# A change to a kernel

A Trainium2 kernel in Tile. Each change is traced through the code before it is run; then its result is given, and at the end why.

## The inputs

From the reference program:

~~~python
kernel_name = 'mk_adaln_d2_jaxref_r4_15f364'
~~~

The reference program's inputs, by name, type and shape:

~~~text
L0_attn_x: float32 [2, 1024, 512]
L0_attn_Wk: float32 [64, 512]
L0_attn_Wv: float32 [64, 512]
L0_attn_Wq: float32 [64, 512]
L0_attn_Wa_w: float32 [64, 512]
L0_attn_Wa_b: float32 [64]
L0_attn_lam: float32 [64]
L0_attn_norm_w: float32 [64]
L0_attn_Wo: float32 [512, 64]
L0_ffn_w_gate_up: float32 [4096, 512]
L0_ffn_w_proj: float32 [512, 2048]
L0_c: float32 [2, 512]
L0_wmod: float32 [512, 3072]
L1_attn_time_decay: float32 [512]
L1_attn_time_first: float32 [512]
L1_attn_time_mix_key: float32 [1, 1, 512]
L1_attn_time_mix_value: float32 [1, 1, 512]
L1_attn_time_mix_receptance: float32 [1, 1, 512]
L1_attn_Wk: float32 [512, 512]
L1_attn_Wv: float32 [512, 512]
L1_attn_Wr: float32 [512, 512]
L1_attn_Wo: float32 [512, 512]
L1_ffn_wq_gate: int32 [1408, 512]
L1_ffn_s_gate: float32 [1408]
L1_ffn_wq_up: int32 [1408, 512]
L1_ffn_s_up: float32 [1408]
L1_ffn_wq_down: int32 [512, 1408]
L1_ffn_s_down: float32 [512]
L1_c: float32 [2, 512]
L1_wmod: float32 [512, 3072]
~~~

## The kernel

This version passes the check below. Parts that the changes do not touch are left out, as marked.

~~~python
from contextlib import ExitStack
import concourse.bass as bass
import concourse.tile as tile
from concourse import mybir
from concourse.masks import make_identity
from concourse._compat import with_exitstack
F32 = mybir.dt.float32
BF16 = mybir.dt.bfloat16
F32R = mybir.dt.float32r
I32 = mybir.dt.int32
AF = mybir.ActivationFunctionType
ALU = mybir.AluOpType
PSUM = bass.MemoryType.PSUM
P = 128
B, S, D = 2, 1024, 512
ND = D // P
TT = 64
NC = S // TT
GT = 2
NG = NC // GT
GROUPS = ((0, 2), (2, 2), (4, 2), (6, 2), (8, 2), (10, 2), (12, 2), (14, 2))
GM = max(n for _, n in GROUPS)
TG = GT * TT
NTOK = GT * P
GF = 4
NTF = GF * P
LAG = 2
DS = 64
LEVELS = (1, 2, 4, 8, 16, 32)
# ... lines 30 to 33 left out
DH = D // 2
MC = 64
LN_EPS = 1e-5
F32_EPS = 1.1920928955078125e-07
@with_exitstack
def block_pair_kernel(ctx: ExitStack, tc: tile.TileContext, a: dict, out: bass.AP):
    nc = tc.nc
    def pool(stack, name, bufs=1, **kw):
        return stack.enter_context(tc.tile_pool(name=name, bufs=bufs, **kw))
    const = pool(ctx, "const")
    xpool = pool(ctx, "xpool")
    small = pool(ctx, "small", bufs=3)
    wts = pool(ctx, "wts")
    w0 = pool(ctx, "w0")
    qp = pool(ctx, "qp", bufs=2)
    def ct(shape, name, dt=F32, p=None):
        return (p or const).tile(shape, dt, tag=name, name=name)
    ident = ct([P, P], "ident")
    make_identity(nc, ident)
    bones = ct([P, P], "bones")
    nc.vector.memset(bones, 0.0)
    nc.vector.memset(bones[0:64, 0:64], 1.0)
    nc.vector.memset(bones[64:128, 64:128], 1.0)
    bcols = bones[:, 0:P:TT]
    bones_h = ct([P, P], "bones_h", BF16)
    nc.vector.tensor_copy(bones_h, bones)
    pick = ct([P, P], "pick")
    nc.vector.tensor_copy(
        pick.rearrange("p (b t) -> p b t", b=B),
        (ident[:, 0:B]).unsqueeze(2).to_broadcast([P, B, TT]),
    )
    pick2 = ident[:, MC:MC + B].unsqueeze(2).to_broadcast([P, B, TT])
    nc.vector.tensor_tensor(
        pick.rearrange("p (b t) -> p b t", b=B), pick.rearrange("p (b t) -> p b t", b=B),
# ... lines 68 to 70 left out
    nc.vector.memset(ones, 1.0)
    mhalf = ct([P, 1], "mhalf")
    nc.vector.memset(mhalf, -0.5)
    eps = {}
    for key, val in (("ln", LN_EPS), ("rms_y", 1e-6), ("rms_h", F32_EPS)):
        eps[key] = ct([P, 1], f"eps_{key}")
        nc.vector.memset(eps[key], val)
    xs = ct([P, NC, D], "xs", p=xpool)
    x = [xs[:, c] for c in range(NC)]
    def load_x(c0, c1):
        for b in range(B):
            nc.sync.dma_start(
                xs[b * TT:(b + 1) * TT, c0:c1, :],
                a["x"][b, c0 * TT:c1 * TT, :].rearrange("(c t) n -> t c n", t=TT),
            )
    def small_vec(src, name, cols):
        t = ct([P, cols], name)
        nc.sync.dma_start(t, src.rearrange("(c p) -> p c", p=P))
        return t
    def twice(src, name):
        t = ct([P, 1], name)
        for b in range(B):
            nc.sync.dma_start(t[b * DS:(b + 1) * DS, :], src.unsqueeze(1))
        return t
    def cond(layer):
        cT = ct([P, ND, B], f"cT{layer}")
        nc.sync.dma_start(cT, a[f"c{layer}"].rearrange("(k p) b -> p k b", p=P))
        sc = ct([P, ND, B], f"sc{layer}")
        nc.scalar.activation(sc, cT, AF.Sigmoid)
        scp = ct([P, ND, MC], f"scp{layer}")
        nc.vector.memset(scp, 0.0)
        nc.vector.tensor_mul(scp[:, :, 0:B], sc, cT)
        return scp
    def load_wmod(wmp, layer, i, eng):
        halves = []
        for s in range(2):
            wm = wmp.tile([P, ND, DH], F32, tag="wm", name=f"wm{layer}_{i}_{s}", bufs=3)
            c0 = i * D + s * DH
            eng.dma_start(
                wm, a[f"wmod{layer}"][:, c0:c0 + DH].rearrange("(k p) n -> p k n", p=P)
            )
            halves.append(wm)
        return halves
    def mod_rows(wm, psp, tag, scp, name, tmp):
        ps = psp.tile([P, D], F32, tag=tag, name=f"ps_{name}")
        for s in range(2):
            for k in range(ND):
                r = k % 2 * MC
                nc.tensor.matmul(
                    ps[r:r + MC, s * DH:(s + 1) * DH], scp[:, k, :], wm[s][:, k, :],
                    start=(k < 2), stop=(k >= 2),
                )
        rows = tmp.tile([P, D], F32, tag="mrow", name=f"mrow_{name}")
        nc.scalar.copy(rows, ps)
        return rows
    def mod_cols(rows, psp, tag, name, plus_one):
        ps = psp.tile([P, ND, B], F32, tag=tag, name=f"pc_{name}")
        for d in range(ND):
            nc.tensor.matmul(
                ps[:, d, :], rows[:, d * P:(d + 1) * P], pick[:, 0:P:TT], start=True, stop=True
            )
        t = ct([P, ND * B], name)
        nc.vector.tensor_scalar_add(t, ps.rearrange("p d b -> p (d b)"), 1.0 if plus_one else 0.0)
        return t
    def mod_gate(rows, psp, tag, name, p):
        ps = psp.tile([P, D], F32, tag=tag, name=f"pg_{name}")
        nc.tensor.matmul(ps, pick, rows, start=True, stop=True)
        g = ct([P, D], name, p=p)
        mag = work.tile([P, D], F32, tag="mag", name=f"mag_{name}")
        nc.scalar.activation(mag, ps, AF.Abs)
        nc.vector.tensor_scalar_max(mag, mag, 0.25)
        nc.vector.tensor_scalar(g, ps, 0.0, 2.0, ALU.is_ge, ALU.mult)
        nc.vector.scalar_tensor_tensor(g, g, 1.0, mag, ALU.subtract, ALU.mult)
        return g
    def norm_tokens(g, tile_of, name):
        mv = small.tile([P, GF, 2], F32, tag="mvf", name=f"mv_{name}")
        for j in range(GF):
            st = small.tile([P, 6], F32, tag="st", name=f"st_{name}_{j}")
            nc.vector.bn_stats(st, x[GF * g + j])
            nc.vector.bn_aggr(mv[:, j, :], st)
        rstd = rsqrt(mv[:, :, 1], 1.0, "ln", GF, name)
        xns = []
        for j in range(GF):
            xn = tile_of(j)
            nc.vector.tensor_scalar(
                xn, x[GF * g + j], mv[:, j, 0:1], rstd[:, j:j + 1], ALU.subtract, ALU.mult
            )
            xns.append(xn)
        return xns
    def modulated(xns, pt_of, ht_of, layer, parts, name):
        for d in range(ND):
            pt = pt_of([P, GF, B, TT], f"pt_{name}_{d}")
            for j in range(GF):
                nc.tensor.transpose(
                    pt[:, j].rearrange("p b t -> p (b t)"), xns[j][:, d * P:(d + 1) * P], ident
                )
            if len(parts) == 1:
                htv = parts[0][:, d]
                ht = htv.rearrange("p (j b t) -> p j b t", j=GF, b=B)
            else:
                ht = ht_of([P, GF, B, TT], f"ht_{name}_{d}")
                htv = ht.rearrange("p j b t -> p (j b t)")
            for b in range(B):
                k = d * B + b
                nc.scalar.activation(
                    ht[:, :, b], pt[:, :, b], AF.Identity,
                    scale=mods[f"cb{layer}"][:, k:k + 1], bias=mods[f"sb{layer}"][:, k:k + 1],
                )
            if len(parts) == 2:
                hh, hl = parts
                nc.scalar.copy(hh[:, d], htv)
                eng = nc.vector if d % 2 else nc.gpsimd
                eng.tensor_tensor(hl[:, d], htv, hh[:, d].bitcast(F32), ALU.subtract)
    def residual(c, po, rs, gate, name):
        t = work.tile([P, D], F32, tag="res", name=f"res_{name}_{c}")
        if rs is None:
            nc.vector.tensor_tensor(t, po, gate, ALU.mult)
        else:
            nc.vector.scalar_tensor_tensor(t, po, rs, gate, ALU.mult, ALU.mult)
        nc.gpsimd.tensor_tensor(x[c], x[c], t, ALU.subtract if name == "w" else ALU.add)
    def rsqrt(src, count, key, n, name):
        r = small.tile([P, n], F32, tag=f"irms_{key}", name=f"rs_{name}")
        nc.vector.tensor_scalar(r, src, 1.0 / count, eps[key], ALU.mult, ALU.add)
        nc.gpsimd.tensor_tensor(r, r, mhalf.to_broadcast([P, n]), ALU.pow)
        return r
    mods = {}
    with ExitStack() as la:
        wgu = [
            wts.tile([P, ND, 2, 4 * P], F32R, tag=f"wa{s}", name=f"wgu{s}") for s in range(4)
# ... lines 200 to 203 left out
        w0a = pool(sp, "w0a")
        wkqa = ct([P, ND, 4, DS], "wkqa", p=w0a)
        wo = ct([P, D], "wo", p=w0a)
        lane = ct([P, 1], "lane", I32, p=w0a)
        nc.gpsimd.iota(lane, pattern=[[0, 1]], base=0, channel_multiplier=1)
        nc.vector.tensor_single_scalar(lane, lane, TT - 1, ALU.bitwise_and)
        cols = ct([P, TT], "cols", I32, p=w0a)
        nc.gpsimd.iota(cols, pattern=[[1, TT]], base=0, channel_multiplier=0)
        masks = {}
        for n, h in enumerate(LEVELS):
# ... lines 214 to 217 left out
            nc.vector.tensor_single_scalar(m, m, 1, ALU.logical_shift_left)
            nc.vector.tensor_tensor(m, m, lh.to_broadcast([P, TT // 2]), ALU.is_equal)
            masks[h] = m
        mdiag = ct([P, TT], "mdiag", I32, p=w0a)
        nc.vector.tensor_tensor(mdiag, cols, lane.to_broadcast([P, TT]), ALU.is_equal)
        ps_p = pool(sp, "ps_p", bufs=2, space=PSUM)
        ps_g = pool(sp, "ps_g", bufs=1, space=PSUM)
        ps_u = pool(sp, "ps_u", bufs=2, space=PSUM)
        ps_c = pool(sp, "ps_c", bufs=1, space=PSUM)
        ps_o = pool(sp, "ps_o", bufs=1, space=PSUM)
        ps_q = pool(sp, "ps_q", bufs=1, space=PSUM)
        proj = work = pool(sp, "proj", bufs=1)
        pair = pool(sp, "pair", bufs=1)
        scan = pool(sp, "scan", bufs=2)
        step = pool(sp, "step", bufs=2)
        gms = [ct([P, GM * 3, TT], f"gm{z}", p=w0a) for z in range(2)]
        for gm in gms:
            nc.gpsimd.memset(gm, 0.0)
        eye = ct([P, TT], "eye", p=w0a)
        nc.vector.tensor_tensor(eye, ident[:, 0:TT], ident[:, TT:P], ALU.add)
        def both(to, weights, moving, start=True, stop=True, **kw):
            for b in range(B):
                rows = slice(b * DS, (b + 1) * DS)
                nc.tensor.matmul(
                    to[rows], weights[rows], moving[rows], start=start, stop=stop, **kw
                )
        def project(g):
            c0, n = GROUPS[g]
            mv = small.tile([P, n, 2], F32, tag="mv", name=f"mv_a_{g}")
            for j in range(n):
                st = small.tile([P, 6], F32, tag="st", name=f"st_a_{g}_{j}")
                nc.vector.bn_stats(st, x[c0 + j])
                nc.vector.bn_aggr(mv[:, j, :], st)
            rstd = rsqrt(mv[:, :, 1], 1.0, "ln", n, f"a_{g}")
            off = small.tile([P, n], F32, tag="off", name=f"off_a_{g}")
            nc.vector.scalar_tensor_tensor(off, mv[:, :, 0], -1.0, rstd, ALU.mult, ALU.mult)
            xns = []
            for j in range(n):
                xn = work.tile([P, D], F32, tag="xn", name=f"xn_a_{g}_{j}", bufs=2)
                nc.scalar.activation(
                    xn, x[c0 + j], AF.Identity, scale=rstd[:, j:j + 1], bias=off[:, j:j + 1]
                )
                xns.append(xn)
            hT = proj.tile([P, ND, n, B, TT], F32, tag="hT", name=f"hTa_{g}")
            de = 4 // n
            for d0 in range(0, ND, de):
                pt = ps_p.tile([P, de, n, B, TT], F32, tag="pp", name=f"pt_a_{g}_{d0}")
                for e in range(de):
                    d = d0 + e
                    for j in range(n):
                        nc.tensor.transpose(
                            pt[:, e, j].rearrange("p b t -> p (b t)"),
                            xns[j][:, d * P:(d + 1) * P], ident,
                        )
                    for b in range(B):
                        k = d * B + b
                        nc.scalar.activation(
                            hT[:, d, :, b], pt[:, e, :, b], AF.Identity,
                            scale=mods["ca0"][:, k:k + 1], bias=mods["sa0"][:, k:k + 1],
                        )
            pk = ps_p.tile([P, 2, n * TT], F32, tag="pp", name=f"pk_{g}")
            pa = ps_p.tile([P, n * TT], F32, tag="pp", name=f"pa_{g}")
            for i in range(3):
                to = pk[:, i, :] if i < 2 else pa
                for d in range(ND):
                    for b in range(B):
                        nc.tensor.matmul(
                            to[b * DS:(b + 1) * DS, :].rearrange("p (j t) -> p j t", j=n),
                            wkqa[:, d, i, :], hT[:, d, :, b],
                            start=(d == 0), stop=(d == ND - 1),
                        )
            sq = proj.tile([P, 2, n * TT], F32, tag="kqsq", name=f"kqsq_{g}")
            nc.scalar.activation(sq, pk, AF.Square)
            al = proj.tile([P, n * TT], F32, tag="al", name=f"al_{g}", bufs=2)
            nc.scalar.activation(al, pa, AF.Tanh, scale=0.5, bias=wab)
            nc.scalar.activation(al, al, AF.Exp, scale=clog, bias=clog)
            pv = ps_p.tile([P, n, DS], F32, tag="pp", name=f"pv_{g}")
            for j in range(n):
                for d in range(ND):
                    nc.tensor.matmul(
                        pv[:, j, :], hT[:, d, j].rearrange("p b t -> p (b t)"), wkqa[:, d, 3, :],
                        start=(d == 0), stop=(d == ND - 1),
                    )
            v = scan.tile([P, n, DS], F32, tag="v", name=f"v_{g}", bufs=3)
            nc.scalar.copy(v, pv)
            m = n // 2
            pn = ps_p.tile([P, m, 2, B], F32, tag="pp", name=f"pn_{g}")
            for z in range(m):
                for i in range(2):
                    nc.tensor.matmul(
                        pn[:, z, i, :], sq[:, i, z * P:(z + 1) * P], bcols, start=True, stop=True
                    )
            rt = small.tile([P, m * 2 * B], F32, tag="rt", name=f"rt_{g}")
            nc.vector.tensor_scalar_max(rt, pn.rearrange("p z i b -> p (z i b)"), 1e-24)
            nc.gpsimd.tensor_tensor(rt, rt, mhalf.to_broadcast([P, m * 2 * B]), ALU.pow)
            rb = proj.tile([P, m * 2 * B, DS], F32, tag="rb", name=f"rb_{g}")
            nc.scalar.copy(rb, rt.unsqueeze(2).to_broadcast([P, m * 2 * B, DS]))
            pr = ps_p.tile([P, 2, n * TT], F32, tag="pp", name=f"pr_{g}")
            for z in range(m):
                for i in range(2):
                    k = (2 * z + i) * B
                    nc.tensor.matmul(
                        pr[:, i, z * P:(z + 1) * P],
                        rb[:, k:k + B, :].rearrange("p b d -> p (b d)"), ident,
                        start=True, stop=True,
                    )
            rn = proj.tile([P, 2, n * TT], F32, tag="rn", name=f"rn_{g}")
            nc.scalar.copy(rn, pr)
            kqr = proj.tile([P, 3, n * TT], F32, tag="kqr", name=f"kqr_{g}", bufs=3)
            nc.vector.tensor_tensor(kqr[:, 0:2], pk, rn, ALU.mult)
            nc.vector.tensor_tensor(kqr[:, 2], kqr[:, 1], al, ALU.mult)
            return kqr, al, v
        def pairs(g, kqr, al, v):
            n = GROUPS[g][1]
            gm = gms[g % 2][:, 0:3 * n]
            kqv = kqr.rearrange("p i (j t) -> p i j t", j=n)
            gmv = gm.rearrange("p (j i) t -> p j i t", j=n)
            kl = pair.tile([P, n, TT], F32, tag="kl", name=f"kl_{g}", bufs=2)
            klf = kl.rearrange("p j t -> p (j t)")
            nc.vector.scalar_tensor_tensor(
                klf, al, 1.0, kqr[:, 0], ALU.subtract, ALU.mult
            )
            pd = ps_g.tile([P, n, TT], F32, tag="pg", name=f"pd_{g}")
            for j in range(n):
                both(pd[:, j], kl[:, j], kqv[:, 1, j])
            nc.vector.copy_predicated(
                gmv[:, :, 2, :], mdiag.unsqueeze(1).to_broadcast([P, n, TT]), pd
            )
            tot = al
            for h in LEVELS:
                nb = TT // (2 * h)
                ps = ps_g.tile([P, n, 3, TT // 2], F32, tag="pg", name=f"pg_{g}_{h}")
                right = kqr.rearrange("p i (n two h) -> p i n two h", two=2, h=h)[:, :, :, 1, :]
                for j in range(n):
                    both(
# ... lines 353 to 355 left out
                nc.vector.copy_predicated(
                    gm.rearrange("p i (n two h) -> p i n two h", two=2, h=h)[:, :, :, 1, :],
                    masks[h].rearrange("p (n h) -> p n h", h=h).unsqueeze(1).to_broadcast(
                        [P, n * 3, nb, h]
                    ),
# ... lines 361 to 364 left out
                nc.vector.tensor_tensor(
                    left, left, tv[:, :, 1].unsqueeze(2).to_broadcast([P, n * nb, h]), ALU.mult
                )
                nc.vector.tensor_tensor(
                    right, right,
                    tv[:, :, 0].unsqueeze(1).unsqueeze(3).to_broadcast([P, 3, n * nb, h]),
                    ALU.mult,
                )
                nxt = pair.tile([P, n * nb], F32, tag=f"tot{h}", name=f"tot_{g}_{h}")
                nc.vector.tensor_tensor(nxt, tv[:, :, 0], tv[:, :, 1], ALU.mult)
                tot = nxt
            atot = scan.tile([P, n], F32, tag="atot", name=f"atot_{g}")
            nc.vector.tensor_copy(atot, tot)
            pe = ps_g.tile([P, n, 2, TT], F32, tag="pg", name=f"pe_{g}")
# ... lines 379 to 381 left out
            kem = scan.tile([P, n, 2, TT], F32, tag="kem", name=f"kem_{g}")
            nc.scalar.copy(kem, pe)
            im = pair.tile([P, n, TT], F32, tag="im", name=f"im_{g}")
            nc.gpsimd.tensor_tensor(
                im, gmv[:, :, 0], eye.unsqueeze(1).to_broadcast([P, n, TT]), ALU.add
            )
            pm2 = ps_g.tile([P, n, TT], F32, tag="pg", name=f"pm2_{g}")
            for j in range(n):
                both(pm2[:, j], gmv[:, j, 0], kem[:, j, 1])
            m2 = pair.tile([P, n, TT], F32, tag="m2", name=f"m2_{g}")
            nc.scalar.copy(m2, pm2)
            pse = ps_g.tile([P, n, TT], F32, tag="pg", name=f"pse_{g}")
            for j in range(n):
                both(pse[:, j], m2[:, j], im[:, j])
            inv = scan.tile([P, n, TT], F32, tag="inv", name=f"inv_{g}")
# ... lines 397 to 399 left out
        def surprise(pe, name):
            t = "_t" if name[-1] == "t" else ""
            sq = step.tile([P, DS], F32, tag=f"sq{t}", name=f"sq_{name}")
            err = step.tile([P, 1], F32, tag=f"err{t}", name=f"err_{name}")
            th = step.tile([P, 1], F32, tag=f"th{t}", name=f"th_{name}")
            nc.scalar.activation(sq, pe, AF.Square, accum_out=err)
            nc.scalar.activation(th, err, AF.Tanh, scale=0.5 / (1.0 + 1e-6))
            return th
        def twice_residual(pu, th, w, name):
            z = "_t" if name[-1] == "t" else ""
            t = step.tile([P, DS], F32, tag=f"rt{z}", name=f"rt_{name}")
            nc.vector.scalar_tensor_tensor(t, w, -2.0, pu, ALU.mult, ALU.add)
            r = step.tile([P, DS], F32, tag=f"r{z}", name=f"r_{name}")
            nc.vector.scalar_tensor_tensor(r, pu, th, t, ALU.mult, ALU.add)
            return r
        def chunk_in(j, ops, name):
            gbv, kqd, kem, inv, atot, v = ops
            h = state[0]
            be = ps_u.tile([P, 2, DS], F32, tag="u", name=f"u_{name}")
            nc.tensor.matmul(
                be, ident, v[:, j].unsqueeze(1).to_broadcast([P, 2, DS]), start=True, stop=True
            )
            for i in range(2):
                both(be[:, i], kqd[:, i, j], h, start=False, skip_group_check=True)
            return be[:, 0], be[:, 1]
        def chunk_out(j, ops, w, yT, ysq, name):
            gbv, kqd, kem, inv, atot, v = ops
            h = state[0]
            ph = ps_c.tile([P, DS], F32, tag="c", name=f"ph_{name}")
            both(ph, kem[:, j, 0], w)
            hn = step.tile([P, DS], F32, tag="h", name=f"h_{name}")
            nc.vector.scalar_tensor_tensor(hn, h, atot[:, j:j + 1], ph, ALU.mult, ALU.add)
            state[0] = hn
            py = ps_o.tile([P, TT], F32, tag="o", name=f"py_{name}")
            both(py, h, kqd[:, 2, j], stop=False)
            both(py, w, gbv[:, j, 2], start=False)
            nc.scalar.copy(yT[:, j % GT, :], py)
            nc.scalar.activation(ysq[:, j % GT, :], py, AF.Square)
        miss = ct([P, NC], "miss", p=w0a)
        size = ct([P, NC], "size", p=w0a)
        def delta_chunk(c, j, ops, yT, ysq):
            gbv, kqd, kem, inv, atot, v = ops
            pu, pe = chunk_in(j, ops, f"{c}")
            b0 = step.tile([P, DS], F32, tag="b0", name=f"b0_{c}")
            nc.vector.tensor_copy(b0, pu)
            pw = ps_c.tile([P, DS], F32, tag="c", name=f"pw_{c}")
            both(pw, inv[:, j], b0)
            wa = step.tile([P, DS], F32, tag="wa", name=f"wa_{c}")
            nc.vector.tensor_copy(wa, pw)
            for o, i in ((pe, 1), (pu, 0)):
                both(o, gbv[:, j, i], wa, start=False, skip_group_check=True)
            r = twice_residual(pu, surprise(pe, f"{c}"), wa, f"{c}")
            pd = ps_c.tile([P, DS], F32, tag="c", name=f"pd_{c}")
            both(pd, inv[:, j], r)
            w = step.tile([P, DS], F32, tag="w", name=f"w_{c}")
            nc.vector.scalar_tensor_tensor(w, pd, 0.5, wa, ALU.mult, ALU.add)
            dw = step.tile([P, DS], F32, tag="dw", name=f"dw_{c}")
            nc.scalar.mul(dw, pd, 0.5)
            chunk_out(j, ops, w, yT, ysq, f"{c}")
            for o, i in ((pe, 1), (pu, 0)):
                both(o, gbv[:, j, i], dw, start=False, skip_group_check=True)
            r = twice_residual(pu, surprise(pe, f"{c}_t"), w, f"{c}_t")
            for t, to in ((r, miss), (w, size)):
                sq = step.tile([P, DS], F32, tag="sq_t", name=f"sq_{c}_{to.name}")
                nc.scalar.activation(sq, t, AF.Square, accum_out=to[:, c:c + 1])
        def general_chunk(c, j, ops, yT, ysq, gp):
            gbv, kqd, kem, inv, atot, v = ops
            pu, pe = chunk_in(j, ops, f"{c}_g")
            be0 = gp.tile([P, 2, DS], F32, tag="b0", name=f"b0_{c}_g")
            w = gp.tile([P, DS], F32, tag="w", name=f"w_{c}_g")
# ... lines 470 to 472 left out
            with tc.For_i(0, TT):
                be = ps_u.tile([P, 2, DS], F32, tag="u", name=f"u_{c}_s")
                nc.tensor.matmul(be, ident, be0, start=True, stop=True)
                pu, pe = be[:, 0], be[:, 1]
                for i in range(2):
                    both(be[:, i], gbv[:, j, i], w, start=False, skip_group_check=True)
                r = twice_residual(pu, surprise(pe, f"{c}_s"), w, f"{c}_s")
                pd = ps_c.tile([P, DS], F32, tag="c", name=f"pd_{c}_s")
                both(pd, inv[:, j], r)
                nc.vector.scalar_tensor_tensor(w, pd, 0.5, w, ALU.mult, ALU.add)
            chunk_out(j, ops, w, yT, ysq, f"{c}_g")
        def attention_out(g, yT, ysq, name):
            pss = ps_o.tile([P, GT], F32, tag="o", name=f"pssy_{name}")
            for j in range(GT):
                both(pss[:, j:j + 1], ysq[:, j], ones)
            r = rsqrt(pss, DS, "rms_y", GT, f"y_{name}")
            for j in range(GT):
                po = ps_o.tile([P, D], F32, tag="o", name=f"poa_{name}_{j}")
                both(po, yT[:, j], wo)
                residual(GT * g + j, po, r[:, j:j + 1], mods["ga0"], "a")
        def scan_all(chunk, p, name):
            h = p.tile([P, DS], F32, tag="h", name=f"h_init{name}")
            nc.vector.memset(h, 0.0)
            state[0] = h
            ops = pairs(0, *project(0))
            modulation(1)
            ahead = project(1)
            for g, (c0, n) in enumerate(GROUPS):
                outs = []
                for c in range(c0, c0 + n):
                    if c % GT == 0:
                        z = c // GT
                        yT = scan.tile([P, GT, TT], F32, tag="yT", name=f"yT_{z}{name}", bufs=4)
                        ysq = scan.tile([P, GT, TT], F32, tag="ysq", name=f"ysq_{z}{name}", bufs=4)
                        outs.append((z, yT, ysq))
                    chunk(c, c - c0, ops, yT, ysq)
                if g + 1 < len(GROUPS):
                    ops = pairs(g + 1, *ahead)
                for z, yT, ysq in outs:
                    attention_out(z, yT, ysq, f"{z}{name}")
                if g + 2 < len(GROUPS):
                    ahead = project(g + 2)
                modulation(n)
                quantize(2 * n)
        load_x(0, GT)
        for key, i, eng in (("sa0", 0, nc.sync), ("ca0", 1, nc.scalar)):
            rows = mod_rows(load_wmod(wmp, 0, i, eng), ps_p, "pp", sc0, key, w0a)
            mods[key] = mod_cols(rows, ps_p, "pp", key, key == "ca0")
        for i, n in enumerate(("wk", "wq", "wa", "wv")):
            nc.sync.dma_start(wkqa[:, :, i, :], a[n].rearrange("(k p) n -> p k n", p=P))
        wab = twice(a["wa_b"], "wab")
        nc.vector.tensor_scalar_mul(wab, wab, 0.5)
        clog = twice(a["lam"], "clog")
        nc.scalar.activation(clog, clog, AF.Exp, scale=-1.0)
        nc.vector.tensor_scalar_add(clog, clog, 1.0)
        nc.vector.reciprocal(clog, clog)
# ... lines 529 to 532 left out
        for b in range(B):
            nc.sync.dma_start(wo[b * DS:(b + 1) * DS, :], a["wo0"])
        nc.vector.tensor_scalar(wo, wo, nw, -1.0, ALU.mult, ALU.mult)
        load_x(GT, 2 * GT)
        load_x(2 * GT, NC)
        def ternary(dst, src, psp, tag, name):
            def qt(tag):
                return qp.tile([P, 512], BF16, tag=tag, name=f"{tag}_{name}")
            st = qp.tile([P, 512], F32, tag="qst", name=f"qst_{name}")
            nc.sync.dma_start(st, src)
            ab = qt("q_ab")
            nc.scalar.activation(ab, st, AF.Abs)
            sg = qt("q_sg")
            nc.scalar.activation(sg, st, AF.Sign)
            pm = psp.tile([P, 512], F32, tag=tag, name=f"pm_{name}")
            nc.tensor.matmul(pm, bones_h, ab, start=True, stop=True)
            sc = qt("q_sc")
            nc.scalar.activation(sc, pm, AF.Copy, scale=1.0 / 64.0)
            d = qt("q_d")
            nc.vector.scalar_tensor_tensor(d, sc, 1.0011717677116394e-08, ab, ALU.max, ALU.subtract)
# ... lines 553 to 556 left out
            nc.vector.tensor_tensor(m, d, m, ALU.mult)
            nc.scalar.copy(dst, m)
        later = [(0, n) for n in ("ga0", "sb0", "cb0", "gb0")]
        later += [(1, n) for n in ("sa1", "ca1", "ga1", "sb1", "cb1", "gb1")]
        def modulation(n):
            for layer, key in later[:n]:
                if key == "sa1":
                    mods["sc1"] = cond(1)
                i = ("sa", "ca", "ga", "sb", "cb", "gb").index(key[:2])
                sc = mods["sc1"] if layer else sc0
                rows = mod_rows(load_wmod(wmp, layer, i, nc.sync), ps_q, "q", sc, key, w0a)
                if key[0] == "g":
                    to = w0a if key == "ga0" else const if layer else w0
                    mods[key] = mod_gate(rows, ps_q, "q", key, to)
                else:
                    mods[key] = mod_cols(rows, ps_q, "q", key, key[0] == "c")
            del later[:n]
        blocks = [(d, s) for s in range(8) for d in range(ND)]
        def quantize(n):
            for d, s in blocks[:n]:
                ternary(
                    wgu[s % 4][:, d, s // 4, :],
                    a["wgu"][d * P:(d + 1) * P, s * 512:(s + 1) * 512], ps_q, "q", f"gu{d}_{s}",
                )
            del blocks[:n]
# ... lines 582 to 584 left out
        held = ct([P, 1], "held", p=w0a)
        nc.vector.tensor_reduce(held, miss, mybir.AxisListType.X, ALU.add)
        pf = ps_q.tile([1, 1], F32, tag="q", name="pf")
        nc.tensor.matmul(pf, held, ones, start=True, stop=True)
        bad = ct([1, 1], "bad", I32, p=w0a)
        nc.vector.tensor_scalar(bad, pf, -1.0, float(P * NC), ALU.mult, ALU.add)
# ... lines 591 to 603 left out
        wp = [wpp.tile([P, 4, D], F32R, tag=f"wp{s}", name=f"wp{s}") for s in range(4)]
# ... lines 605 to 607 left out
        def ffn_norm(g):
            return norm_tokens(g, lambda j: ffn.tile(
                [P, D], F32, tag="xnf", name=f"xn_f_{g}_{j}", bufs=GF
            ), f"f_{g}")
        def ffn_parts(g, xns):
            hh = ffn.tile([P, ND, NTF], F32R, tag="hh", name=f"hh_{g}", bufs=1)
            hl = ffn.tile([P, ND, NTF], F32R, tag="hl", name=f"hl_{g}", bufs=1)
            modulated(
                xns, lambda shape, n: misc.tile(shape, F32, tag="gu", name=n),
                lambda shape, n: ffn.tile(shape, F32, tag="ht", name=n), "0", (hh, hl), f"f_{g}",
            )
            return hh, hl
        def ternary_ffn(g, parts, between):
            acc = ffn.tile([P, NTF], F32, tag="acc", name=f"acc_{g}", bufs=1)
            pos = [
                ps_o.tile([P, D], F32, tag=f"po{j}", name=f"pof_{g}_{j}") for j in range(GF)
            ]
            def project_out(i, *hs):
                for z, part in enumerate(hs):
                    for j in range(GF):
                        nc.tensor.matmul(
                            pos[j], part[:, j * P:(j + 1) * P], wp[i // 4][:, i % 4, :],
                            start=(i == 0 and z == 0), stop=(i == NH0 - 1 and z == 1),
                        )
            hs = []
            for i in range(NH0):
                gu = []
                for s in range(2):
                    o = misc.tile([P, NTF], F32, tag="gu", name=f"gu_{g}_{i}_{s}")
# ... lines 637 to 646 left out
                sg = ffn.tile([P, NTF], F32, tag="sg", name=f"sg_{g}_{i}")
# ... lines 648 to 651 left out
                h1 = ffn.tile([P, NTF], F32R, tag="h0h", name=f"h0h_{g}_{i}", bufs=LAG + 1)
                nc.scalar.copy(h1, h)
                h2 = ffn.tile([P, NTF], F32R, tag="h0l", name=f"h0l_{g}_{i}", bufs=LAG + 1)
# ... lines 655 to 657 left out
                else:
                    hq = ffn.tile([P, NTF], F32, tag="hq", name=f"hq_{g}_{i}", bufs=1)
# ... lines 660 to 671 left out
            pss = misc.tile([P, GF], F32, tag="gu", name=f"pssf_{g}")
# ... lines 673 to 680 left out
        HS = 4
        NS = -(-NH1 // HS)
# ... lines 683 to 689 left out
        def set_width(s):
            return min(HS, NH1 - s * HS)
        def gate_up(s, dt=F32R, name=""):
            return wts.tile([P, ND, 2, HS * P], dt, tag=f"wa{s}", name=f"wi{s}{name}")
        def down(s, dt=F32R, name=""):
            n = set_width(s)
            if s == NS - 1:
                return ffn.tile([P, n, D], dt, tag="wd", name=f"wdi{s}{name}", bufs=1)
            return wpp.tile([P, n, D], dt, tag=f"wp{s * 3}", name=f"wdi{s}{name}")
        def to_float(t, src, stage, col, junk, name):
            n = t.shape[-1]
            st = stage()[:, 0:n]
            nc.sync.dma_start(st, src)
            nc.scalar.activation(t, st, AF.Identity, bias=zp)
            if junk is not None:
                nc.scalar.activation(
                    junk[:, 0:n], t.bitcast(F32), AF.Square, accum_out=isize[:, col:col + 1]
                )
        def convert_gate_up(s, t, stage, junk=None):
            n = set_width(s) * P
            for d in range(ND):
                for z, key in enumerate(("wq_gate", "wq_up")):
                    to_float(
                        t[:, d, z, 0:n], a[key][d * P:(d + 1) * P, s * HS * P:s * HS * P + n],
                        stage, (s * ND + d) * 2 + z, junk, f"g{s}_{d}_{z}",
                    )
        def convert_down(i, wdi, stage, junk=None):
            to_float(
                wdi[i // HS][:, i % HS], a["wq_down"][i * P:(i + 1) * P, :], stage,
                NS * ND * 2 + i, junk, f"d{i}",
            )
        def int_parts(g, xns, split, name, pt_of, ht_of):
            if split and g % 2:
                hp = wts.tile([P, 2, ND, NTF], F32R, tag="wa3", name=f"hp_{g}{name}")
                hps = [hp[:, z] for z in range(2)]
            else:
                hps = [
                    wpp.tile(
                        [P, ND, NTF], F32R if split else F32, tag=f"wp{1 + z}", name=f"hp_{g}_{z}{name}"
                    ) for z in range(1 + split)
                ]
            modulated(xns, pt_of, ht_of, "1", hps, f"i_{g}{name}")
            return hps
        wkvr = []
        def load_w1(s):
            key = ("wk1", "wv1", "wr1", "wo1")[s]
            t = wpp.tile([P, ND, D], F32, tag=f"wp{s}", name=f"w1_{key}")
            nc.sync.dma_start(t, a[key].rearrange("(k p) n -> p k n", p=P))
            wkvr.append(t)
        HB = 2 * B
# ... lines 740 to 745 left out
        table, pts = [], []
        def exp(to, src, func=AF.Exp, scale=-1.0):
            with tc.issue_after(table[0].ins):
                nc.scalar.activation(to, src, func, scale=scale)
        def keys_values():
            kvt = wts.tile([P, 4 * HS * P * 2], F32, tag="wa3", name="kvt")
            nk, nv = HB * (TG + 1), HB * TG
            for z in range(2):
                o = z * (nk + 2 * nv)
                keys.append(kvt[:, o:o + nk].rearrange("p (r t) -> p r t", r=HB))
                vals.append(kvt[:, o + nk:o + nk + nv].rearrange("p (r t) -> p r t", r=HB))
                recs.append(
                    kvt[:, o + nk + nv:o + nk + 2 * nv].rearrange("p (r t) -> p r t", r=HB)
                )
                nc.gpsimd.memset(keys[z][:, :, 0:1], -1e38)
            stage.append(kvt[:, 2 * (nk + 2 * nv):2 * (nk + 2 * nv) + HS * P].bitcast(I32))
        def tokens(g):
            mv = small.tile([P, GT, 2], F32, tag="mv", name=f"mv_w_{g}")
            for j in range(GT):
                st = small.tile([P, 6], F32, tag="st", name=f"st_w_{g}_{j}")
# ... lines 766 to 768 left out
            off = small.tile([P, GT], F32, tag="off", name=f"off_w_{g}")
            nc.vector.scalar_tensor_tensor(off, mv[:, :, 0], -1.0, rstd, ALU.mult, ALU.mult)
            xns = []
            for j in range(GT):
                xn = qp.tile([P, D], F32, tag="qst", name=f"xn_w_{g}_{j}")
# ... lines 774 to 777 left out
            if g == 0:
                n = ND * B * (TG + 1)
                h0 = wts.tile([P, 4 * HS * P * 2], F32, tag="wa2", name="hT_w_0")
                hT = h0[:, 0:n].rearrange("p (r t) -> p r t", r=ND * B)
                diff = h0[:, n:n + ND * B * TG].rearrange("p (r t) -> p r t", r=ND * B)
            else:
                hT = at.tile([P, ND * B, TG + 1], F32, tag="hT", name=f"hT_w_{g}", bufs=2)
                diff = at.tile([P, ND * B, TG], F32, tag="diff", name=f"diff_{g}")
# ... lines 786 to 789 left out
            for d0 in range(0, ND, 2):
                pt = (pts[0] if pts else misc).tile(
# ... lines 792 to 810 left out
        def front(g, hT, diff):
            for i in range(3):
                xm = []
                for d, tag in enumerate(("q_ab", "q_sg", "q_sc", "q_m")):
                    t = qp.tile([P, B, TG], F32, tag=tag, name=f"xm_{g}_{i}_{d}")
# ... lines 816 to 821 left out
                for z in range(2):
                    ps = misc.tile([P, HB, TG], F32, tag="gu", name=f"pkvr_{g}_{i}_{z}")
# ... lines 824 to 844 left out
        def front_early():
            keys_values()
            return tokens(0)
# ... lines 848 to 873 left out
    with ExitStack() as lr:
        pw = pool(lr, "ps_pw", bufs=2, space=PSUM)
        pts.append(pool(lr, "ps_pt", bufs=2, space=PSUM))
        at = pool(lr, "at", bufs=1)
# ... lines 878 to 880 left out
        exp(pos, pos, scale=1.0)
# ... lines 882 to 895 left out
        def flat(t):
            return t.rearrange("p r t -> p (r t)")
        def recurrence(g, z, rw):
            k, v, ez = keys[z], vals[z], recs[z]
            name = f"{g}_{z}"
            m = at.tile([P, HB, TG + 1], F32, tag="m", name=f"m_{name}", bufs=2)
# ... lines 902 to 905 left out
            dd = at.tile([P, HB, TG], F32, tag="dd", name=f"dd_{name}", bufs=2)
# ... lines 907 to 909 left out
            sv = at.tile([P, 2, HB, TG + 1], F32, tag="sv", name=f"sv_{name}")
            ee = at.tile([P, 2, HB, TG], F32, tag="ee", name=f"ee_{name}")
# ... lines 912 to 928 left out
            nd = at.tile([P, 2, HB, TG + 1], F32, tag="nd", name=f"nd_{name}", bufs=2)
# ... lines 930 to 950 left out
        def rwkv_out(g, rw):
            for j in range(GT):
                po = pw.tile([P, D], F32, tag="pw", name=f"pow_{g}_{j}")
                for c in range(ND):
                    for b in range(B):
                        nc.tensor.matmul(
                            po[b * TT:(b + 1) * TT], rw[:, c, b, j * TT:(j + 1) * TT],
                            wo1[:, c, :], start=(c == 0), stop=(c == ND - 1),
                        )
                residual(GT * g + j, po, None, mods["ga1"], "w")
# ... lines 961 to 967 left out
        sdn = w0.tile([P, D], F32, tag="gb0", name="sdn")
# ... lines 969 to 971 left out
        for g in range(NG):
            rw = at.tile([P, ND, B, TG], F32, tag="rw", name=f"rw_{g}")
# ... lines 974 to 980 left out
            if g < NS:
                junk = at.tile([P, HS * P], F32, tag="junk", name=f"junk_{g}")
                wgi.append(gate_up(g))
                convert_gate_up(g, wgi[g], lambda: stage[0], junk)
        xn2 = [
            at.tile([P, 2, D], F32, tag="hT", name=f"xn_i_{j}", bufs=2) for j in range(2)
        ]
        parts = int_parts(
            0, norm_tokens(0, lambda j: xn2[j // 2][:, j % 2], "i_0"), True, "",
            lambda shape, n: misc.tile(shape, F32, tag="gu", name=n),
            lambda shape, n: qp.tile(shape, F32, tag="qst", name=n),
        )
        wdi = [down(0)]
        for i in range(HS):
            junk = at.tile([P, HS * P], F32, tag="junk", name=f"junk_d{i}")
            convert_down(
                i, wdi, (lambda: stage[0]) if i % 2 else
                (lambda: w0.tile([P, D], I32, tag="gb0", name="ist_d")), junk
# ... lines 999 to 1002 left out
    def int_stage():
        return ffn.tile([P, D], I32, tag="ist", name="ist", bufs=3)
    def gu_tile(shape, n):
        return misc.tile(shape, F32, tag="gu", name=n)
    def ht_tile(shape, n):
        return ffn.tile(shape, F32, tag="ht", name=n)
    def int_norm(g, name):
        return norm_tokens(g, lambda j: ffn.tile(
            [P, D], F32, tag="xnf", name=f"xn_i_{g}_{j}{name}", bufs=GF
        ), f"i_{g}{name}")
    def int_out(g, pos, name):
        for j in range(GF):
            c = GF * g + j
            o = ffn.tile([P, D], F32, tag="oi", name=f"oi_{c}{name}", bufs=GF)
# ... lines 1017 to 1025 left out
    def int_ffn(g, parts, wgi, wdi, between, name):
        pos = [
            ps_o.tile([P, D], F32, tag=f"po{j}", name=f"poi_{g}_{j}{name}") for j in range(GF)
        ]
        last_part = len(parts) - 1
        def project_out(i, *hs):
            for z, part in enumerate(hs):
                for j in range(GF):
                    nc.tensor.matmul(
                        pos[j], part[:, j * P:(j + 1) * P], wdi[i // HS][:, i % HS, :],
                        start=(i == 0 and z == 0), stop=(i == NH1 - 1 and z == last_part),
                    )
        def project_last(i, *hs):
            for j in range(GF):
                for z, part in enumerate(hs):
                    nc.tensor.matmul(
                        pos[j], part[:, j * P:(j + 1) * P], wdi[i // HS][:, i % HS, :],
                        start=False, stop=(z == last_part),
                    )
        hs = []
        for i in range(NH1):
            gu = []
            for s in range(2):
                o = misc.tile([P, NTF], F32, tag="gu", name=f"gui_{g}_{i}_{s}{name}")
# ... lines 1050 to 1056 left out
            th = ffn.tile([P, NTF], F32, tag="th", name=f"th_{g}_{i}{name}", bufs=LAG + 2)
# ... lines 1058 to 1061 left out
            if last_part:
                h1 = ffn.tile([P, NTF], F32R, tag="h0h", name=f"h1h_{g}_{i}", bufs=LAG + 1)
                nc.scalar.copy(h1, h)
                h2 = ffn.tile([P, NTF], F32R, tag="h0l", name=f"h1l_{g}_{i}", bufs=LAG + 1)
# ... lines 1066 to 1076 left out
    NF = NC // GF
    wdi += [down(s) for s in range(1, NS)]
    for g in range(NF):
        later = []
        def between(i):
            if g == 0 and i + HS < NH1:
                junk = ffn.tile([P, D], F32, tag="ist", name=f"junk_e{i}", bufs=3)
                convert_down(i + HS, wdi, int_stage, junk)
            if g + 1 < NF:
                if i == NH1 - 5:
                    later.append(int_norm(g + 1, ""))
                if i == NH1 - 3:
                    later.append(int_parts(
                        g + 1, later.pop(), True, "", gu_tile, ht_tile
                    ))
# ... lines 1092 to 1096 left out
    pf = misc.tile([1, 1], F32, tag="gu", name="pfi")
# ... lines 1098 to 1113 left out
            hp = int_parts(g, xns, False, "_g", gu_tile, ht_tile)
            int_ffn(g, hp, wgf, wdf, lambda i: None, "_g")
    lf.close()
_SRC = {
# ... lines 1118 to 1134 left out
def kernel(**inputs):
# ... lines 1136 to 1140 left out
    for short, (name, transposed) in _SRC.items():
# ... lines 1142 to 1148 left out
        args[short] = nc.dram_tensor(
            f"in_{short}", v.shape, mybir.dt.from_np(v.dtype), kind="ExternalInput"
        ).ap()
    out = nc.dram_tensor("out_0", (B, S, D), F32, kind="ExternalOutput").ap()
# ... lines 1153 to 1157 left out
~~~

## The check

Each version is built for the chip and then run in the instruction-level simulator with its race detector on. The run must end, and the outputs must be finite and agree with the reference within bounds. A version can fail by a data race, a semaphore race, a deadlock, NaN or inf, wrong values, a read of memory that it has not written, or a refusal by the build. The simulator fills memory that was never written with NaN and refuses most reads of bytes that still belong to an earlier tile. Tile gives a tile its slot at its first write; tiles of one tag take their slots in the order in which the code first writes them, while other ready work may be reordered; a deadlock over slots is found when the kernel is built.

## Change 1, to the kernel above

~~~diff
--- before.py
+++ after.py
@@ -243,28 +243,35 @@
                 )
         def project(g):
             c0, n = GROUPS[g]
-            mv = small.tile([P, n, 2], F32, tag="mv", name=f"mv_a_{g}")
-            for j in range(n):
+            al = proj.tile([P, n * TT], F32, tag="al", name=f"al_{g}", bufs=2)
+            kqr = proj.tile([P, 3, n * TT], F32, tag="kqr", name=f"kqr_{g}", bufs=3)
+            v = scan.tile([P, n, DS], F32, tag="v", name=f"v_{g}", bufs=3)
+            for z in range(0, n, GT):
+                s = slice(z * TT, (z + GT) * TT)
+                project_two((c0 + z) // GT, kqr[:, :, s], al[:, s], v[:, z:z + GT])
+            return kqr, al, v
+        def project_two(g, kqr, al, v):
+            mv = small.tile([P, GT, 2], F32, tag="mv", name=f"mv_a_{g}")
+            for j in range(GT):
                 st = small.tile([P, 6], F32, tag="st", name=f"st_a_{g}_{j}")
-                nc.vector.bn_stats(st, x[c0 + j])
+                nc.vector.bn_stats(st, x[GT * g + j])
                 nc.vector.bn_aggr(mv[:, j, :], st)
-            rstd = rsqrt(mv[:, :, 1], 1.0, "ln", n, f"a_{g}")
-            off = small.tile([P, n], F32, tag="off", name=f"off_a_{g}")
+            rstd = rsqrt(mv[:, :, 1], 1.0, "ln", GT, f"a_{g}")
+            off = small.tile([P, GT], F32, tag="off", name=f"off_a_{g}")
             nc.vector.scalar_tensor_tensor(off, mv[:, :, 0], -1.0, rstd, ALU.mult, ALU.mult)
             xns = []
-            for j in range(n):
+            for j in range(GT):
                 xn = work.tile([P, D], F32, tag="xn", name=f"xn_a_{g}_{j}", bufs=2)
                 nc.scalar.activation(
-                    xn, x[c0 + j], AF.Identity, scale=rstd[:, j:j + 1], bias=off[:, j:j + 1]
+                    xn, x[GT * g + j], AF.Identity, scale=rstd[:, j:j + 1], bias=off[:, j:j + 1]
                 )
                 xns.append(xn)
-            hT = proj.tile([P, ND, n, B, TT], F32, tag="hT", name=f"hTa_{g}")
-            de = 4 // n
-            for d0 in range(0, ND, de):
-                pt = ps_p.tile([P, de, n, B, TT], F32, tag="pp", name=f"pt_a_{g}_{d0}")
-                for e in range(de):
+            hT = proj.tile([P, ND, GT, B, TT], F32, tag="hT", name=f"hTa_{g}")
+            for d0 in range(0, ND, 2):
+                pt = ps_p.tile([P, 2, GT, B, TT], F32, tag="pp", name=f"pt_a_{g}_{d0}")
+                for e in range(2):
                     d = d0 + e
-                    for j in range(n):
+                    for j in range(GT):
                         nc.tensor.transpose(
                             pt[:, e, j].rearrange("p b t -> p (b t)"),
                             xns[j][:, d * P:(d + 1) * P], ident,
@@ -275,58 +282,45 @@
                             hT[:, d, :, b], pt[:, e, :, b], AF.Identity,
                             scale=mods["ca0"][:, k:k + 1], bias=mods["sa0"][:, k:k + 1],
                         )
-            pk = ps_p.tile([P, 2, n * TT], F32, tag="pp", name=f"pk_{g}")
-            pa = ps_p.tile([P, n * TT], F32, tag="pp", name=f"pa_{g}")
+            pk = ps_p.tile([P, 3, TG], F32, tag="pp", name=f"pk_{g}")
             for i in range(3):
-                to = pk[:, i, :] if i < 2 else pa
                 for d in range(ND):
                     for b in range(B):
                         nc.tensor.matmul(
-                            to[b * DS:(b + 1) * DS, :].rearrange("p (j t) -> p j t", j=n),
+                            pk[b * DS:(b + 1) * DS, i, :].rearrange("p (j t) -> p j t", j=GT),
                             wkqa[:, d, i, :], hT[:, d, :, b],
                             start=(d == 0), stop=(d == ND - 1),
                         )
-            sq = proj.tile([P, 2, n * TT], F32, tag="kqsq", name=f"kqsq_{g}")
-            nc.scalar.activation(sq, pk, AF.Square)
-            al = proj.tile([P, n * TT], F32, tag="al", name=f"al_{g}", bufs=2)
-            nc.scalar.activation(al, pa, AF.Tanh, scale=0.5, bias=wab)
+            sq = proj.tile([P, 2, TG], F32, tag="kqsq", name=f"kqsq_{g}")
+            nc.scalar.activation(sq, pk[:, 0:2, :], AF.Square)
+            nc.scalar.activation(al, pk[:, 2, :], AF.Tanh, scale=0.5, bias=wab)
             nc.scalar.activation(al, al, AF.Exp, scale=clog, bias=clog)
-            pv = ps_p.tile([P, n, DS], F32, tag="pp", name=f"pv_{g}")
-            for j in range(n):
+            pv = ps_p.tile([P, GT, DS], F32, tag="pp", name=f"pv_{g}")
+            for j in range(GT):
                 for d in range(ND):
                     nc.tensor.matmul(
                         pv[:, j, :], hT[:, d, j].rearrange("p b t -> p (b t)"), wkqa[:, d, 3, :],
                         start=(d == 0), stop=(d == ND - 1),
                     )
-            v = scan.tile([P, n, DS], F32, tag="v", name=f"v_{g}", bufs=3)
             nc.scalar.copy(v, pv)
-            m = n // 2
-            pn = ps_p.tile([P, m, 2, B], F32, tag="pp", name=f"pn_{g}")
-            for z in range(m):
-                for i in range(2):
-                    nc.tensor.matmul(
-                        pn[:, z, i, :], sq[:, i, z * P:(z + 1) * P], bcols, start=True, stop=True
-                    )
-            rt = small.tile([P, m * 2 * B], F32, tag="rt", name=f"rt_{g}")
-            nc.vector.tensor_scalar_max(rt, pn.rearrange("p z i b -> p (z i b)"), 1e-24)
-            nc.gpsimd.tensor_tensor(rt, rt, mhalf.to_broadcast([P, m * 2 * B]), ALU.pow)
-            rb = proj.tile([P, m * 2 * B, DS], F32, tag="rb", name=f"rb_{g}")
-            nc.scalar.copy(rb, rt.unsqueeze(2).to_broadcast([P, m * 2 * B, DS]))
-            pr = ps_p.tile([P, 2, n * TT], F32, tag="pp", name=f"pr_{g}")
-            for z in range(m):
-                for i in range(2):
-                    k = (2 * z + i) * B
-                    nc.tensor.matmul(
-                        pr[:, i, z * P:(z + 1) * P],
-                        rb[:, k:k + B, :].rearrange("p b d -> p (b d)"), ident,
-                        start=True, stop=True,
-                    )
-            rn = proj.tile([P, 2, n * TT], F32, tag="rn", name=f"rn_{g}")
+            pn = ps_p.tile([P, 2, B], F32, tag="pp", name=f"pn_{g}")
+            for i in range(2):
+                nc.tensor.matmul(pn[:, i, :], sq[:, i, :], bcols, start=True, stop=True)
+            rt = small.tile([P, 2 * B], F32, tag="rt", name=f"rt_{g}")
+            nc.vector.tensor_scalar_max(rt, pn.rearrange("p i b -> p (i b)"), 1e-24)
+            nc.gpsimd.tensor_tensor(rt, rt, mhalf.to_broadcast([P, 2 * B]), ALU.pow)
+            rb = proj.tile([P, 2 * B, DS], F32, tag="rb", name=f"rb_{g}")
+            nc.scalar.copy(rb, rt.unsqueeze(2).to_broadcast([P, 2 * B, DS]))
+            pr = ps_p.tile([P, 2, TG], F32, tag="pp", name=f"pr_{g}")
+            for i in range(2):
+                nc.tensor.matmul(
+                    pr[:, i, :], rb[:, i * B:(i + 1) * B, :].rearrange("p b d -> p (b d)"), ident,
+                    start=True, stop=True,
+                )
+            rn = proj.tile([P, 2, TG], F32, tag="rn", name=f"rn_{g}")
             nc.scalar.copy(rn, pr)
-            kqr = proj.tile([P, 3, n * TT], F32, tag="kqr", name=f"kqr_{g}", bufs=3)
-            nc.vector.tensor_tensor(kqr[:, 0:2], pk, rn, ALU.mult)
+            nc.vector.tensor_tensor(kqr[:, 0:2], pk[:, 0:2], rn, ALU.mult)
             nc.vector.tensor_tensor(kqr[:, 2], kqr[:, 1], al, ALU.mult)
-            return kqr, al, v
         def pairs(g, kqr, al, v):
             n = GROUPS[g][1]
             gm = gms[g % 2][:, 0:3 * n]
@@ -422,7 +416,7 @@
             for i in range(2):
                 both(be[:, i], kqd[:, i, j], h, start=False, skip_group_check=True)
             return be[:, 0], be[:, 1]
-        def chunk_out(j, ops, w, yT, ysq, name):
+        def chunk_out(c, j, ops, w, yT, ysq, name):
             gbv, kqd, kem, inv, atot, v = ops
             h = state[0]
             ph = ps_c.tile([P, DS], F32, tag="c", name=f"ph_{name}")
@@ -433,8 +427,8 @@
             py = ps_o.tile([P, TT], F32, tag="o", name=f"py_{name}")
             both(py, h, kqd[:, 2, j], stop=False)
             both(py, w, gbv[:, j, 2], start=False)
-            nc.scalar.copy(yT[:, j % GT, :], py)
-            nc.scalar.activation(ysq[:, j % GT, :], py, AF.Square)
+            nc.scalar.copy(yT[:, c % GT, :], py)
+            nc.scalar.activation(ysq[:, c % GT, :], py, AF.Square)
         miss = ct([P, NC], "miss", p=w0a)
         size = ct([P, NC], "size", p=w0a)
         def delta_chunk(c, j, ops, yT, ysq):
@@ -455,7 +449,7 @@
             nc.vector.scalar_tensor_tensor(w, pd, 0.5, wa, ALU.mult, ALU.add)
             dw = step.tile([P, DS], F32, tag="dw", name=f"dw_{c}")
             nc.scalar.mul(dw, pd, 0.5)
-            chunk_out(j, ops, w, yT, ysq, f"{c}")
+            chunk_out(c, j, ops, w, yT, ysq, f"{c}")
             for o, i in ((pe, 1), (pu, 0)):
                 both(o, gbv[:, j, i], dw, start=False, skip_group_check=True)
             r = twice_residual(pu, surprise(pe, f"{c}_t"), w, f"{c}_t")
@@ -480,7 +474,7 @@
                 pd = ps_c.tile([P, DS], F32, tag="c", name=f"pd_{c}_s")
                 both(pd, inv[:, j], r)
                 nc.vector.scalar_tensor_tensor(w, pd, 0.5, w, ALU.mult, ALU.add)
-            chunk_out(j, ops, w, yT, ysq, f"{c}_g")
+            chunk_out(c, j, ops, w, yT, ysq, f"{c}_g")
         def attention_out(g, yT, ysq, name):
             pss = ps_o.tile([P, GT], F32, tag="o", name=f"pssy_{name}")
             for j in range(GT):
~~~

### Trace

1. The diff, hunk by hunk.
   - `project`: creates `al`, `kqr` and `v` (tags "al", "kqr", "v") and calls the new `project_two` on slices of them.
   - `project_two`, norm part: `mv`, `off`, `rstd` and `xn` use GT, and x is indexed as `x[GT * g + j]`. `hT` is sized by GT, and the `pt` step is fixed at 2.
   - Projections: `pk` becomes `[P, 3, TG]`, `pa` is gone, and `sq` and Tanh read slices of `pk`.
   - Norm reduction: `pn`, `rt` and `rb` lose their `m` dimension, and `pr` and `rn` are sized by TG. `kqr` is written through the argument, and the return is gone.
   - `chunk_out` gains `c`, indexes `yT` and `ysq` by `c % GT`, and both callers are changed.

2. Trips of `project`. Each entry of `GROUPS` is (2g, 2), so n = 2 = GT. `range(0, 2, 2)` gives z = 0 only.
   - `s` = slice(0, 128), and `(c0 + z) // GT` = g for g = 0, 3 and 7 (c0 = 0, 6, 14).
   - The arguments are `kqr[:, :, 0:128]` = [128, 3, 128], `al[:, 0:128]` = [128, 128] and `v[:, 0:2]` = [128, 2, 64]. These cover the tiles in full, so no byte is left as NaN for `pairs` or `chunk_in`.
   - `project_two` is defined after `project` in the same scope, but the first call is in `scan_all`. That function is itself defined later, so the name is bound.

3. x indices. The old `x[c0 + j]` and the new `x[GT * g + j]` give 0, 1 for g = 0; 6, 7 for g = 3; 14, 15 for g = 7. `load_x` writes all of these: (0, GT), (GT, 2·GT) and (2·GT, NC).

4. Do the earlier `tile()` calls change slots? A slot is given at first write. The first write of `al` is the Tanh, of `v` the copy from `pv`, and of `kqr` the multiply by `rn`. Per tag the sequence stays `al_0, al_1, ...`, and likewise for the others.
   - Live tiles: `pairs(0)` takes set 0, `project(1)` writes set 1, `pairs(1, ...)` is traced, then `project(2)`.
   - The third `al` needs `al_0` released. Its readers are in `pairs(0)`, ahead of that point, so bufs=2 suffices.
   - `v` has bufs=3. `v_0` is read by chunks 0 and 1, traced before `project(2)`, so no cycle forms.
   - `kqr_0` is last read by chunk 1's `kqd[:, 2, j]`, if `kqd` is `kqr`. The return of `pairs` is in an omitted line. With three buffers, `kqr_3` is written in the g = 1 trip, after those readers.

5. The new `pk`. Bytes per partition are 3·128·4 = 1536, below the 2048 of one bank. The widest tile of tag "pp" is `pt` at 2·2·2·64·4 = 2048, so the slot size is unchanged.
   - Outputs: for i = 2, b = 1 the output is rows 64:128, bytes 1024 to 1536 of the bank. Each matmul moves [128, 2, 64] = 128 columns with M = 64, and the rearrange of a 128-wide row to (2, 64) is exact.

6. Does `start=(d == 0)` for i = 2 destroy i = 0 or 1, now that all three share a bank? The Trainium skill's page on PSUM says that `first_mm` clears the written-bits over the bank and the quadrants written, and leaves data alone.
   - Order for i = 0: (d0, b0) start in quadrants 0 and 1, (d0, b1) start in quadrants 2 and 3, then d = 1, 2, 3 for both, with stop at d = 3.
   - Only then does i = 1 start, then i = 2. No group in a quadrant is open when another clears its bits, and b = 0 and b = 1 sit in different quadrants. Finished sums keep their data, and each i = 2 product overwrites first and then adds.
   - The contraction uses all 128 rows, so the two halves are column tiles, not row tiles. The row-tile collision rule is not met.

7. Can ScalarE read the bank while TensorE still writes the i = 2 part? `sq` reads `pk[:, 0:2, :]`, disjoint bytes from the i = 2 output, and PSUM collisions go by bank and quadrant. The framework orders any same-bank pair of two engines within a tensor, and `sq` is traced after all 24 matmuls. It therefore waits for the last of them.
   - The Tanh read and the Square read are both on ScalarE, a strict FIFO.
   - The VectorE read of `pk[:, 0:2]` needs `rn`, which depends through `pr`, `rb`, `rt` and `pn` on `sq`. The Tanh is ordered against that read by the same bank tracking.

8. Does "pp" with two slots still move?
   - `pt` at d0 = 0 and at d0 = 2 take the two slots, then `pk` takes one freed slot and holds it until the kqr multiply.
   - `pv` takes the other, freed by the ScalarE activations of the second `pt`. The copy into `v` frees it, `pn` takes it, `tensor_scalar_max` frees it, `pr` takes it, and `rn` frees it.
   - Slots come from a free pool, so `pk`'s long life blocks only its own slot. None of `pv`, `pn` or `pr` waits on `pk`'s release. At the next `project`, both slots become free once the kqr multiply is done.

9. The norm reduction. With n = 2, m was 1, and the old `k` = (0 + i)·B gives 0 and 2. The new `rb[:, i * B:(i + 1) * B, :]` is 0:2 and 2:4.
   - `pn[:, i, :]` is [128, 2] from `sq[:, i, :]` ([128, 128]) and `bcols` ([128, 2]).
   - `rt` is [128, 4], and `mhalf` is broadcast to 4. The GpSimd pow touches SBUF only.
   - `pr` is 2·128·4 = 1024 bytes, and `pr[:, i, :]` = [128, 128]. `rn` matches.

10. Final products. `kqr[:, 0:2]` on the passed view is [128, 2, 128], and `pk[:, 0:2]` and `rn` have the same shape. The multiply has one PSUM input, so the limit of one is kept. `kqr[:, 2]` = `kqr[:, 1]` · `al`, each [128, 128], with `al` written by Tanh then Exp. `wab` and `clog` are set before `scan_all` could use them on the printed order.

11. `chunk_out`. j = c − c0 with c0 even: c = 0, 1 gives 0, 1; c = 7 gives j = 1 and c % 2 = 1; c = 15 gives 1 both ways. Both halves of `yT` and `ysq` are written before `attention_out`. `delta_chunk` and `general_chunk` both have `c` in their arguments and now pass six values plus the name. Lines 470 to 472 and 591 to 603 are left out and are not guessed at.

12. Weighing. With every group two wide the rewrite reduces to the former arithmetic, except for the Tanh input, which moves into `pk`'s bank. That is the riskiest access. It is closed by `start=(d == 0)` falling only after the previous i has reached `stop=(d == ND - 1)`, and by same-bank ordering of `sq` behind the i = 2 matmuls. No fault was found, and the forecast is that the version passes.

Verdict before the run: it passes the check (chance of passing: 95 in 100).

### Result

The version passed the check.

## Why change 1 passed

A near version deadlocked:

~~~text
DeadlockException: Deadlock detected!
Tile pt_a_2_2_863 (needed by I-864, InstMatmult from kernel.py::268) is waiting for a slot of tag 'pp' of pool 'ps_p' (bufs=2); all of that tag's slots are held by pt_a_2_0_849, pt_a_2_1_856.
Tile xn_a_2_2_844 (needed by I-845, InstActivation from kernel.py::257) is waiting for a slot of tag 'xn' of pool 'proj' (bufs=2); all of that tag's slots are held by xn_a_2_0_840, xn_a_2_1_842.
Tile sdn_8886 (needed by I-8887, InstDMACopy from kernel.py::969) is waiting for a slot of tag 'gb0' of pool 'w0' (bufs=1); all of that tag's slots are held by gb0_1492.
[cut]
~~~

From that version to this one (the hunks that bear on the fault; 6 others are left out):

~~~diff
--- before.py
+++ after.py
@@ -19,5 +19,5 @@
 GT = 2
 NG = NC // GT
-GROUPS = ((0, 2), (2, 2), (4, 4), (8, 4), (12, 4))
+GROUPS = ((0, 2), (2, 2), (4, 2), (6, 2), (8, 2), (10, 2), (12, 2), (14, 2))
 GM = max(n for _, n in GROUPS)
 TG = GT * TT
@@ -244,26 +244,33 @@
         def project(g):
             c0, n = GROUPS[g]
-            mv = small.tile([P, n, 2], F32, tag="mv", name=f"mv_a_{g}")
-            for j in range(n):
+            al = proj.tile([P, n * TT], F32, tag="al", name=f"al_{g}", bufs=2)
+            kqr = proj.tile([P, 3, n * TT], F32, tag="kqr", name=f"kqr_{g}", bufs=3)
+            v = scan.tile([P, n, DS], F32, tag="v", name=f"v_{g}", bufs=3)
+            for z in range(0, n, GT):
+                s = slice(z * TT, (z + GT) * TT)
+                project_two((c0 + z) // GT, kqr[:, :, s], al[:, s], v[:, z:z + GT])
+            return kqr, al, v
+        def project_two(g, kqr, al, v):
+            mv = small.tile([P, GT, 2], F32, tag="mv", name=f"mv_a_{g}")
+            for j in range(GT):
                 st = small.tile([P, 6], F32, tag="st", name=f"st_a_{g}_{j}")
-                nc.vector.bn_stats(st, x[c0 + j])
+                nc.vector.bn_stats(st, x[GT * g + j])
                 nc.vector.bn_aggr(mv[:, j, :], st)
-            rstd = rsqrt(mv[:, :, 1], 1.0, "ln", n, f"a_{g}")
-            off = small.tile([P, n], F32, tag="off", name=f"off_a_{g}")
+            rstd = rsqrt(mv[:, :, 1], 1.0, "ln", GT, f"a_{g}")
+            off = small.tile([P, GT], F32, tag="off", name=f"off_a_{g}")
             nc.vector.scalar_tensor_tensor(off, mv[:, :, 0], -1.0, rstd, ALU.mult, ALU.mult)
             xns = []
-            for j in range(n):
+            for j in range(GT):
                 xn = work.tile([P, D], F32, tag="xn", name=f"xn_a_{g}_{j}", bufs=2)
                 nc.scalar.activation(
-                    xn, x[c0 + j], AF.Identity, scale=rstd[:, j:j + 1], bias=off[:, j:j + 1]
+                    xn, x[GT * g + j], AF.Identity, scale=rstd[:, j:j + 1], bias=off[:, j:j + 1]
                 )
                 xns.append(xn)
-            hT = proj.tile([P, ND, n, B, TT], F32, tag="hT", name=f"hTa_{g}")
-            de = 4 // n
-            for d0 in range(0, ND, de):
-                pt = ps_p.tile([P, de, n, B, TT], F32, tag="pp", name=f"pt_a_{g}_{d0}")
-                for e in range(de):
+            hT = proj.tile([P, ND, GT, B, TT], F32, tag="hT", name=f"hTa_{g}")
+            for d0 in range(0, ND, 2):
+                pt = ps_p.tile([P, 2, GT, B, TT], F32, tag="pp", name=f"pt_a_{g}_{d0}")
+                for e in range(2):
                     d = d0 + e
-                    for j in range(n):
+                    for j in range(GT):
                         nc.tensor.transpose(
                             pt[:, e, j].rearrange("p b t -> p (b t)"),
~~~

The place where this could most easily have broken is the `xn` tag, which has `bufs=2`. In each `pt`, the transposes read every tile in `xns`, and the loop over `d0` returns to all of them. Each `xn` therefore stays live until the last `d0`, so the code needs as many slots as it makes `xn` tiles per call. In the passing version `for j in range(GT)` makes two. Every entry of `GROUPS` is also two wide, so the kernel before the change was already safe.

The near version has `(4, 4)` as group 2 and loops `for j in range(n)` with n = 4. `xn_a_2_2` waits while `xn_a_2_0` and `xn_a_2_1` hold both slots. Those two are released only after the transposes into the last `pt`. With `de = 4 // n` = 1 there are four `pt` tiles. `pt_a_2_2` waits for a slot held by `pt_a_2_0` and `pt_a_2_1`, and neither of these can be finished without `xn_a_2_2`. That closes the cycle.

The message names both waits. The rule that decides the case is that a slot returns only after the tile's last reader, and it is applied here to the code's `bufs=2`. The `sdn` wait on `gb0` is likely a later consequence. Tile found the deadlock while building, so nothing reached a chip.

The trace in hindsight. The forecast was right. Step 2 came closest to deciding it: n = 2 = GT gives one trip of `project_two`, with full-width slices. Recounted: `pk` takes 1536 bytes, `pt` 2048, and there are 24 projection matmuls.

The trace never set the number of `xn` tiles per call against `bufs=2`. Step 8 walked only "pp", and step 4 only `al`, `v` and `kqr`, so the near version's cycle was left untested. The result settles for the simulator that the shared bank of `pk` in steps 6 and 7 and the slots in steps 4 and 8 hold. Step 4 depended on the left-out return of `pairs`, and step 10 on the left-out call of `scan_all`.

To carry over. When a change alters how many tiles of one tag a loop collects before a later loop reads them all repeatedly, compare that count with the tag's `bufs`, and check whether the consumer's own slots can be released before the last tile is written.
